# A change to a kernel

A Trainium2 kernel in raw Bass. Each change is traced through the code before it is run; then its result is given, and at the end why.

## The inputs

From the reference program:

~~~python
kernel_name = 'mk_decoder_postln_d1_seqx_r4_5dc5e0'
~~~

The reference program's inputs, by name, type and shape:

~~~text
x: float32 [4, 512, 256]
ctx_512: float32 [4, 512, 128]
L0_attn_emb_weight: float32 [32, 16]
L0_attn_qkv_w: float32 [3072, 256]
L0_attn_o_w: float32 [256, 1024]
L0_xattn_Wk: float32 [256, 256]
L0_xattn_bk: float32 [256]
L0_xattn_Wq: float32 [256, 256]
L0_xattn_bq: float32 [256]
L0_xattn_Wv: float32 [256, 256]
L0_xattn_bv: float32 [256]
L0_xattn_Wck: float32 [128, 256]
L0_xattn_bck: float32 [256]
L0_xattn_Wcq: float32 [256, 256]
L0_xattn_bcq: float32 [256]
L0_xattn_Wcv: float32 [128, 256]
L0_xattn_bcv: float32 [256]
L0_xattn_Wp: float32 [256, 256]
L0_xattn_bp: float32 [256]
L0_ffn_W1: float32 [256, 64]
L0_ffn_b1: float32 [64]
L0_ffn_W2: float32 [64, 8]
L0_ffn_b2: float32 [8]
L0_ffn_Wa: float32 [8, 256, 1024]
L0_ffn_Wb: float32 [8, 1024, 256]
~~~

## The kernel

This version passes the check below. Parts that the changes do not touch are left out, as marked.

~~~python
from contextlib import ExitStack
import numpy as np
import concourse.bass as bass
from concourse import mybir
from concourse.alu_op_type import AluOpType as ALU
ACT = mybir.ActivationFunctionType
AX = mybir.AxisListType
F32, F16, I32 = mybir.dt.float32, mybir.dt.float16, mybir.dt.int32
P = 128
B, S, C, CC = 4, 512, 256, 128
NT = S // P
KC = C // P
# ... lines 13 to 16 left out
GROUPS = H2 // G2
CG = G2 * D2
# ... lines 19 to 37 left out
class Transposed:
# ... lines 39 to 43 left out
    def tensor(self, pe, ready, first=0, end=B):
        for n, (b, k) in list(enumerate(self.steps))[first * KC:end * KC]:
# ... lines 46 to 54 left out
    def scalar(self, act, first=0, end=B):
        for n, (b, k) in list(enumerate(self.steps))[first * KC:end * KC]:
# ... lines 57 to 59 left out
    def vector(self, dve, first=0, end=B):
        for n, (b, k) in list(enumerate(self.steps))[first * KC:end * KC]:
            bank, xs = self.banks[n % len(self.banks)], slice(b * S, (b + 1) * S)
            dve.wait_ge(self.sm["hi"], n + 1)
            dve.tensor_tensor(self.lo[:, k, xs], bank[:, :], self.hi[:, k, xs], ALU.subtract).then_inc(self.sm["out"], 1)
    def done(self, engine, end=B):
        engine.wait_ge(self.sm["out"], KC * end)
class LayerNorm:
    def __init__(self, nc, ctx, name, x_acc):
        self.sm = semaphores(nc, ctx, name, "stats aggr var root inv shift even odd")
# ... lines 70 to 87 left out
    def factors(self, dve, b):
        sm, own = self.sm, slice(b * NT, (b + 1) * NT)
        dve.wait_ge(sm["root"], b + 1)
        dve.reciprocal(self.rs[:, 2, own], self.rs[:, 1, own]).then_inc(sm["inv"], 1)
        dve.wait_ge(sm["inv"], b + 1)
        dve.scalar_tensor_tensor(self.rs[:, 3, own], self.mv[:, own, 0], -1.0, self.rs[:, 2, own], ALU.mult, ALU.mult
                                 ).then_inc(sm["shift"], 1)
    def even(self, engine, b):
        engine.wait_ge(self.sm["shift"], b + 1)
        for t in range(b * NT, (b + 1) * NT, 2):
            engine.tensor_scalar(self.x[t], self.x[t], self.mv[:, t, 0:1], self.rs[:, 2, t:t + 1], ALU.subtract, ALU.mult
# ... lines 99 to 107 left out
QK_AT, CQ_AT, CK_AT = 0, KC * GROUPS * P, KC * GROUPS * P + KC * C
# ... lines 109 to 127 left out
def product(pe, out, parts, first=True, last=True):
    steps = [s for wh, wl, xh, xl in parts for s in ((wh, xh), (wl, xh), (wh, xl))]
    for i, (w, x) in enumerate(steps):
# ... lines 131 to 136 left out
def store_cross(sp, second, halves2, c, halves):
    row = 2 * S
    for i in range(2):
        at = 2 * (c // 2 * 2 + i) * P * row + c % 2 * CG * row + S
        sp.dma_start(bass.AP(halves2.tensor, at, [[row, CG], [P * row, 2], [1, S]]), halves[i * CG:(i + 1) * CG, :, :]
                     ).then_inc(second.sm["st_cross"], DMA)
def move_queries(engine, second, halves2, u, q):
    row = 2 * S
    part, pairs = P * row, 2 * row
    for i in range(2):
        o, at = i * P // 2, 2 * u * part + i * CG // 2 * row
        qd = q[o:o + 3 * D2, :, :, :].rearrange("p h x s -> p (h x s)")
        engine.dma_start(qd[0:2 * D2], bass.AP(halves2.tensor, at, [[pairs, D2], [part, 2], [1, pairs]])
                         ).then_inc(second.sm["moved"], DMA)
        engine.dma_start(qd[2 * D2:], bass.AP(halves2.tensor, at, [[pairs, D2], [1, pairs]])).then_inc(second.sm["moved"], DMA)
def move_keys(engine, second, halves2, u, k):
    row = 2 * S
    part, pairs = P * row, 2 * row
    for i in range(2):
        o, at = i * P // 2, 2 * u * part + (CG + i * CG // 2) * row
        kd = k[o:o + 3 * D2, :, :, :].rearrange("p h x s -> p (h x s)")
        engine.dma_start(kd[0:2 * D2], bass.AP(halves2.tensor, at, [[pairs, D2], [0, 2], [1, pairs]])
                         ).then_inc(second.sm["moved"], DMA)
        engine.dma_start(kd[2 * D2:], bass.AP(halves2.tensor, at + part, [[pairs, D2], [1, pairs]])
                         ).then_inc(second.sm["moved"], DMA)
def attention_1(nc, io, x_acc, xhi, xlo, ident, second, lines32, lines16, far_lines, halves2):
    with ExitStack() as ctx:
# ... lines 164 to 190 left out
        ps = [sb(f"ps{h}", [P, S]) for h in range(2)]
# ... lines 192 to 196 left out
        bank_s, bank_m, bank_e = ([bank(f"{n}{i}") for i in range(2)] for n in "sme")
# ... lines 198 to 211 left out
        bank_br = [*bank_m, bank_a]
        UNITS = PAIRS * B
        SLOTS = UNITS + 4
        LAST = UNITS - 2
        MOVES = 13
        TURN2, CONTEXT2, SELF2, QUERIES2, KEYS2 = (0, 1), 2, 3, 4, 5
        def out_banks(u, qb):
            return bank_s if u >= LAST and qb % 2 == 1 else bank_e
# ... lines 220 to 310 left out
        def tensor(pe):
# ... lines 312 to 314 left out
            for i, to in enumerate((*bank_s, bank_a, *bank_m, *bank_s)):
# ... lines 316 to 319 left out
            def proj_qk(u, i):
# ... lines 321 to 333 left out
                for n, (w, x, k) in enumerate(steps):
                    mm = pe.matmul(bank_a[:, :], w[:, k, o:o + P], x[:, k, xs], start=n == 0, stop=n == len(steps) - 1)
                mm.then_inc(sm["pe_a"], 1)
            def proj_v(u):
                pe.wait_ge(sm["dve_a"], 2 * u + 2)
                o = u % PAIRS * W_UNIT + 2 * P
                for t in range(NT):
                    tok = slice(u // PAIRS * S + t * P, u // PAIRS * S + (t + 1) * P)
                    steps = [(x, w, k) for k in range(KC) for x, w in ((xhi, whi), (xhi, wlo), (xlo, whi))]
                    for n, (x, w, k) in enumerate(steps):
# ... lines 344 to 346 left out
            def maximum(u, qb):
# ... lines 348 to 354 left out
                for h in range(2):
                    pe.matmul(bank_m[h][:, :], n[h * D1:(h + 1) * D1, 0, qb * P:(qb + 1) * P], n[h * D1:(h + 1) * D1, 2, ::-1],
# ... lines 357 to 387 left out
            def sums(u):
# ... lines 389 to 395 left out
                else:
                    pe.wait_ge(sm["dve_x"], 4 * u if u <= LAST else 4 * u - 1)
# ... lines 398 to 404 left out
            def project_out(u, qb):
# ... lines 406 to 411 left out
                if n == 4 * LAST + 1:
                    pe.wait_ge(sm["act_s"], 8 * UNITS)
                elif n > 4 * LAST + 1:
                    pe.wait_ge(sm["dve_e1"], n - 1 - 4 * LAST)
# ... lines 416 to 419 left out
                for n, (i, w) in enumerate(((0, wohi), (0, wolo), (1, wohi))):
# ... lines 421 to 426 left out
            def bridge(e):
# ... lines 428 to 446 left out
                else:
                    pe.wait_ge(sm["dve_br"], TURN2[1] + 1)
                    at = [QK_AT + c * GROUPS * P if e == SELF2 else CQ_AT + c * C for c in range(KC)]
                    mm = product(pe, to[:, :], [(second.whi[:, o:o + P], second.wlo[:, o:o + P], xhi[:, c, 0:S], xlo[:, c, 0:S])
                                                for c, o in enumerate(at)])
# ... lines 452 to 481 left out
        def scalar(act):
# ... lines 483 to 506 left out
            for i, (to, frm) in enumerate(((line_r[:, 0:S], bank_s[0]), (line_r[:, S:], bank_s[1]), (line_near, bank_a))):
                act.wait_ge(sm["st_pe"], i + 1)
                act.activation(to, frm[0:H1, :], ACT.Copy).then_inc(sm["st_ev"], 1)
            for kb in range(NT):
                act.wait_ge(sm["st_pe"], kb + 4)
                act.activation(far_st[:, kb, 0, :], (*bank_m, *bank_s)[kb][0:H1, :], ACT.Copy).then_inc(sm["st_ev"], 1)
# ... lines 513 to 560 left out
            for t in range(SLOTS):
                for i in range(NT):
# ... lines 563 to 587 left out
                    if 0 <= t - 4 < LAST:
# ... lines 589 to 597 left out
        def vector(dve):
            turned.vector(dve, 0, 1)
            def split_w(n):
                k, cut = w_cuts[n]
                dve.wait_ge(sm["wsa"], n + 1)
                dve.scalar_tensor_tensor(wlo[:, k, cut], wst[n], WS, whi[:, k, cut], ALU.mult, ALU.subtract).then_inc(sm["wsb"], 1)
            def split_wo():
                dve.wait_ge(sm["woa"], 1)
                dve.scalar_tensor_tensor(wolo[:, :, :], wost[:, :, :], WS, wohi[:, :, :], ALU.mult, ALU.subtract
                                         ).then_inc(sm["wob"], 1)
            def split_w2(n):
                dve.wait_ge(sm["w2_hi"], n + 1)
                dve.scalar_tensor_tensor(second.wlo[:, W2_CUTS[n]], w2_raw, WS, second.whi[:, W2_CUTS[n]], ALU.mult, ALU.subtract
                                         ).then_inc(sm["w2_lo"], 1)
            def bridge(e):
                frm = bank_br[e % 3][:, :]
                dve.wait_ge(sm["act_br"], e + 1)
                if e in TURN2:
                    k = e - TURN2[0]
                    dve.tensor_tensor(xlo[:, k, 0:S], frm, xhi[:, k, 0:S], ALU.subtract).then_inc(sm["dve_br"], 1)
                elif e == CONTEXT2:
                    dve.tensor_tensor(second.clo[:, 0:S], frm, second.chi[:, 0:S], ALU.subtract).then_inc(sm["dve_br"], 1)
                else:
                    to, o = {SELF2: (second.nat, 0), QUERIES2: (second.natc, GROUPS), KEYS2: (natk, GROUPS + GROUPS // 2)}[e]
                    dve.scalar_tensor_tensor(to[:, 1, :], frm, second.bias[:, o:o + 1], to[:, 0, :], ALU.add, ALU.subtract
                                             ).then_inc(second.sm["dve_self" if e == SELF2 else "dve_cross"], 1)
            def low_sum(h):
                dve.wait_ge(sm["act_ps"], 2 * UNITS - 1 + h)
                dve.tensor_tensor(psh[h][:, 1, :], ps[h][:, :], psh[h][:, 0, :], ALU.subtract).then_inc(sm["dve_lo"], 1)
            split_w(0)
            split_w(1)
            for kb in range(NT):
                dve.wait_ge(sm["st_ev"], 2 * kb + 4)
                dve.tensor_tensor(far_st[:, kb, 1, :], (*bank_m, *bank_s)[kb][0:H1, :], far_st[:, kb, 0, :], ALU.subtract
                                  ).then_inc(sm["st_ev"], 1)
            def low(u, i):
                n = nat[u % 2]
                dve.wait_ge(sm["act_a"], 2 * u + 1 + i)
                dve.tensor_tensor(n[:, 2 * i + 1, :], bank_a[:, :], n[:, 2 * i, :], ALU.subtract).then_inc(sm["dve_a"], 1)
            def maximum(u, qb):
# ... lines 638 to 641 left out
                for h in range(2):
# ... lines 643 to 645 left out
                    dve.tensor_tensor_reduce(junk[h][:, :], bank_m[h][:, :], rtile[:, u % 3, h, qb * P:qb * P + S], 1.0,
                                             -3e38, ALU.add, ALU.max, mx[u % 2][:, qb, h:h + 1]).then_inc(sm["dve_b"], 1)
            def add_bias(u, j):
                kb, h = divmod(j, 2)
                first, end, at = near_columns(kb)
# ... lines 651 to 653 left out
                dve.tensor_tensor(bank_s[h][:, first:end], bank_s[h][:, first:end],
                                  near[:, u % PAIRS * 2 + h, at:at + end - first], ALU.add).then_inc(sm["dve_s"], 1)
            def low_o(u):
                dve.wait_ge(sm["act_o"], u + 1)
                dve.scalar_tensor_tensor(a16[u % 2][:, 1, :], bank_o[:, :], 1 / WS, a16[u % 2][:, 0, :], ALU.mult, ALU.subtract
# ... lines 659 to 664 left out
            def add_out(u, qb):
                dve.wait_ge(sm["pe_e0"], 4 * u + qb + 1)
                dve.wait_ge(sm["dve_r"], u + 1)
                if u % PAIRS > 0 and u <= LAST:
                    dve.wait_ge(sm["pool_x"], 4 * u - 3 + qb)
                if u > LAST:
                    dve.wait_ge(sm["dve_e1"], 4 * (u - 1 - LAST) + qb + 1)
                o = (u // PAIRS * NT + qb) * C
                dve.scalar_tensor_tensor(x_acc[:, o:o + C], out_banks(u, qb)[0][:, 0:C], r[u % 2][:, 0, qb:qb + 1], x_acc[:, o:o + C],
                                         ALU.mult, ALU.add).then_inc(sm["dve_x"], 1)
                if u >= LAST:
                    dve.wait_ge(sm["pe_e1"], 4 * u + qb + 1)
                    dve.wait_ge(sm["dve_x"], 4 * u + qb + 1)
                    dve.scalar_tensor_tensor(x_acc[:, o:o + C], out_banks(u, qb)[1][:, 0:C], r[u % 2][:, 1, qb:qb + 1], x_acc[:, o:o + C],
                                             ALU.mult, ALU.add).then_inc(sm["dve_e1"], 1)
            for t in range(SLOTS):
                for i in range(NT):
# ... lines 682 to 706 left out
                    if t == 11 and i == 1:
                        dve.wait_ge(sm["cst2"], 4 * DMA)
                        dve.tensor_scalar(second.bias[:, :], second.braw[:, :], WS, None, ALU.mult).then_inc(sm["bias"], 1)
# ... lines 710 to 719 left out
        def gpsimd(pool):
# ... lines 721 to 731 left out
            def low_sum(u, h):
                pool.wait_ge(sm["act_ps"], 2 * u + h + 1)
                pool.tensor_tensor(psh[h][:, 1, :], ps[h][:, :], psh[h][:, 0, :], ALU.subtract).then_inc(sm["pool_lo"], 1)
# ... lines 735 to 740 left out
            for t in range(SLOTS + 1):
                for i in range(NT):
                    u = t - 4 if i > 0 else t - 5
                    if 0 <= u < LAST:
# ... lines 745 to 758 left out
def attention_2_and_experts(nc, io, x_acc, xhi, xlo, ident, second, halves2, out):
    with ExitStack() as ctx:
# ... lines 761 to 769 left out
        ps = semaphores(nc, ctx, "post", "pe_y act_y pe_w dve_w stats aggr var root inv scaled pe_x act_x total dve_lo")
        rt = semaphores(nc, ctx, "rt", "ld one pe act v")
        ex = semaphores(nc, ctx, "ex", "wa0 wa1 wb0 wb1 first hi lo pe_up act_h hh hl pe_down acc "
                                       "stats aggr var root inv normed stored")
# ... lines 774 to 794 left out
        bank_m, bank_s = ([bank(f"{n}{i}") for i in range(3)] for n in "ms")
# ... lines 796 to 799 left out
        pv3, ps3, pr3 = sb("p_mv", [P, B * NT, 2]), sb("p_st", [P, B * NT, 6]), sb("p_rs", [P, 3, B * NT])
        tile = [x_acc[:, n * C:(n + 1) * C] for n in range(B * NT)]
        totals, pooled = sb("totals", [P, KC, B]), sb("pooled", [P, KC, B])
        w1, b1, w2 = sb("w1", [P, KC, RH]), sb("b1", [RH, 1]), sb("w2", [RH + 1, E])
        ht, one = sb("ht", [RH + 1, B]), sb("one", [B, P])
        ahead, place, number = sb("ahead", [B, E, E]), sb("place", [B, TOPK, E]), sb("number", [B, E])
        own = sb("own", [B, B, TOPK])
        top, p, den = sb("top", [B, 2]), sb("p", [B, E]), sb("den", [B, 2])
        gt, eq, rank, sel = sb("gt", [B, E, E]), sb("eq", [B, E, E]), sb("rank", [B, E]), sb("sel", [B, TOPK, E])
        pick, best, tot = sb("pick", [B, 2, TOPK, E]), sb("best", [B, 2, TOPK]), sb("tot", [B, 2])
        spread = sb("spread", [B, 2, B, TOPK])
        wbc, chosen = sb("wbc", [P, B * TOPK]), sb("chosen", [1, B * TOPK], I32)
        loads = ((w1[:, :, :], io["W1"].rearrange("(k p) h -> p k h", p=P)), (b1[:, :], io["b1"]), (w2[:, :], io["W2b"]),
                 (ahead[:, :, :], io["ahead"]), (place[:, :, :], io["place"]), (number[:, :], io["number"]),
                 (own[:, :, :], io["own"]))
        HALF = KC * FF
        raw = [vy[:, i * 2 * HALF:(i + 1) * 2 * HALF] for i in range(2)]
        q12, pt16 = (t.rearrange(f"p {d} -> p ({d})") for t, d in ((qk[:, :, :, :, :], "a h x s"), (pts[:, :, :, :], "a h s")))
        ewhi = [second.cx[:, :, :].rearrange("p a s -> p (a s)"), q12[:, 0:2 * HALF], halves(pt16, 0, 2 * HALF)]
        ewlo = [halves(flat, 0, 2 * HALF), q12[:, 2 * HALF:], halves(pt16, 2 * HALF, 2 * HALF)]
        hid = [t.rearrange("p (f s) -> p f s", f=FT) for t in
               [second.held[:, i * FT * S:(i + 1) * FT * S] for i in range(2)] +
               [halves(pt16, (4 + 2 * i) * HALF, FT * S) for i in range(2)]]
        hh, hl = [hid[0], hid[2]], [hid[1], hid[3]]
        hs = second.early[:, 4 * S:].bitcast(F32)
        h = [hs[:, i * S:(i + 1) * S] for i in range(4)]
        up = [*bank_m, bank_s[0]]
        down = [bank_s[1 + t % 2][:, 0:C] for t in range(NT)]
        st, mv, rs = sb("st", [P, B * NT, 6]), sb("mv", [P, B * NT, 2]), sb("rs", [P, 3, B * NT])
# ... lines 829 to 844 stand in the diff
        CUT = 2 * HALF // CUTS
        UNITS_E = B * TOPK
        ROUNDS = FT + 3
        SLOTS = range(2, UNITS_E + 3)
        def post_at(n, steps):
            for b, parts in enumerate(steps):
                if n in parts:
                    return b, parts.index(n)
            return None, 0
        def late_bank(b, i):
            return bank_m[1 + i] if b == LATE else (bank_a, bank_o)[i]
        def order_of_bank_a():
            for n in CLOCK:
                for x in range(2):
                    u, i = unit_at(n, TURN[x])
                    if u is not None:
                        yield "turn", 2 * u + x
                for name, first, least in (("cross", CROSS, 2), ("self", SELF, 1), ("rows", ROWS_AT, 0)):
                    u, i = unit_at(n, first)
                    if u is not None and u >= least:
                        yield name, u
                for name, steps in (("turn y", TURN_Y), ("product", PRODUCT), ("turn x", TURN_X)):
                    b, i = post_at(n, steps)
                    if b is not None:
                        yield name, 2 * b + i
        def unit_at(n, first, steps=1):
            u, i = divmod(n - first, SLOT)
# ... lines 872 to 882 left out
        before = dict(zip(uses[1:], uses))
# ... lines 884 to 889 left out
        def sync(sp):
# ... lines 891 to 925 left out
            sp.wait_ge(ps["act_y"], KC * (LATE + 1))
# ... lines 927 to 945 left out
        def tensor(pe):
# ... lines 947 to 999 left out
            def maximum(u, i):
# ... lines 1001 to 1006 left out
                for h in range(2):
# ... lines 1008 to 1010 left out
                    mm[h] = pe.matmul(bank_m[j % 3][:, 0:keys], q[u % 3][o:o + ROW_M, pair, x, qb * P:(qb + 1) * P],
                                      k[u % 3][o:o + ROW_M, pair, x, 0:keys], start=True, stop=x == 1)
                if x == 0:
                    for n in range(2):
                        for h in range(2):
                            j, o = 32 * u + 2 * i + h, h * FAR
                            mm[h] = pe.matmul(bank_m[j % 3][:, qb * P:(qb + 1) * P], identm[o:o + FAR, n, :],
# ... lines 1018 to 1075 left out
            def turn_x(b, c, to):
                pe.wait_ge(ps["scaled"], NT * (b + 1))
# ... lines 1078 to 1080 left out
            def route(r, part, to):
                first, n = ROUTED[r][0], ROUTED[r][1] - ROUTED[r][0]
                if part == 0:
                    pe.wait_ge(rt["act"], 3 * r + 1)
                    if r == 0:
                        pe.wait_ge(rt["ld"], len(loads) * DMA)
                        pe.wait_ge(rt["one"], 2)
                    for c in range(KC):
                        mm = pe.matmul(to[0:RH, 16:16 + n], w1[:, c, :], pooled[:, c, first:first + n], start=c == 0, stop=c == KC - 1)
                elif part == 1:
                    pe.wait_ge(rt["act"], 3 * r + 2)
                    mm = pe.matmul(to[0:n, 32:32 + E], ht[:, 0:n], w2[:, :], start=True, stop=True)
                else:
                    pe.wait_ge(rt["v"], STEPS * r + STEPS - 2)
                    mm = pe.matmul(to[:, 64:64 + 2 * n * TOPK], one[0:n, :], spread[0:n, :, 0:n, :], start=True, stop=True)
                mm.then_inc(rt["pe"], 1)
            def upward(u, f):
                c3, b = u % TOPK, u // TOPK
                if f == 0:
# ... lines 1100 to 1102 left out
                    if u == 0:
                        pe.wait_ge(rt["v"], STEPS)
                        pe.wait_ge(ps["dve_w"], 2 * (LATE + 1))
# ... lines 1106 to 1110 left out
                for i, (w, m, c) in enumerate(steps):
# ... lines 1112 to 1114 left out
            def downward(u, t, part):
# ... lines 1116 to 1121 left out
                for i, (a, w, f) in list(enumerate(steps))[13 * part:13 + 13 * part]:
# ... lines 1123 to 1128 left out
            for n in CLOCK:
                u, i = unit_at(n, MAX, SLOT)
                if u is not None:
                    maximum(u, i)
                u, i = unit_at(n, SCORE, SLOT)
# ... lines 1134 to 1138 left out
                for x in range(2):
                    u, i = unit_at(n, TURN[x])
                    if u is not None:
                        turn_back(u, x)
                u, i = unit_at(n, CROSS, 2)
                if u is not None and u > 1 and (u % 2 == 0 or i == 0):
                    project_cross(u, i)
                u, i = unit_at(n, SELF, 2)
                if u is not None and u > 0:
                    project_self(u, i)
                u, i = unit_at(n, ROWS_AT)
                if u is not None:
                    rows(u)
                b, i = post_at(n, TURN_Y)
                if b is not None:
                    bank_a_free(pe, "turn y", 2 * b + i)
                    turn_y(b, i, bank_a)
                b, i = post_at(n, PRODUCT)
                if b is not None:
                    bank_a_free(pe, "product", 2 * b + i)
                    product_y(b, i, bank_a)
                b, i = post_at(n, TURN_X)
                if b is not None:
                    bank_a_free(pe, "turn x", 2 * b + i)
                    turn_x(b, i, bank_a)
                if n in LATE_PRODUCT:
                    product_y(LATE, LATE_PRODUCT.index(n), late_bank(LATE, LATE_PRODUCT.index(n)))
                if n in (FIRST, SECOND, SPREAD):
                    if n == FIRST:
                        pe.wait_ge(sm["dve_b"], 32 * UNITS)
                    route(0, (FIRST, SECOND, SPREAD).index(n), bank_m[0])
                u, i = unit_at(n, VALUE, SLOT)
                if u is not None and i % 2 == 0:
                    pv(u, i // 2)
                if 0 <= n - UP0 < 3:
                    upward(0, n - UP0)
            LAST = B - 1
            for slot in SLOTS:
                for n in range(ROUNDS):
# ... lines 1178 to 1191 stand in the diff
                        turn_x(LATE, 0, bank_a)
                    if (slot, n) == (4, 1):
                        turn_x(LATE, 1, bank_o)
                    if (slot, n) == (4, 4):
                        pe.wait_ge(ps["dve_lo"], KC * LAST - 1)
                        turn_x(LAST, 0, bank_a)
                    if (slot, n) == (4, 5):
                        pe.wait_ge(ps["dve_lo"], KC * LAST)
                        turn_x(LAST, 1, bank_o)
                    if (slot, n) == (4, 8):
                        pe.wait_ge(ps["dve_lo"], KC * B)
                        route(1, 0, bank_a)
                    if (slot, n) == (5, 0):
                        route(1, 1, bank_a)
                    if (slot, n) == (5, 3):
                        route(1, 2, bank_a)
                    u = slot - 3
                    if u >= 0 and n < 2 * NT:
                        downward(u, n // 2, n % 2)
        def scalar(act):
            act.wait_ge(sm["st_cross"], 4 * DMA)
            act.wait_ge(sm["st_self"], DMA)
            move_keys(act, second, halves2, 0, k[0])
            def make(n):
                b, part = fill(n)
                frm, xs = bank_s[n % 3], slice(b * S, (b + 1) * S)
                act.wait_ge(sm["pe_f"], n + 1)
# ... lines 1219 to 1265 left out
            def root_y(b, count=1):
                own_t = slice(b * NT, (b + count) * NT)
                act.wait_ge(ps["var"], b + count)
                act.activation(pr3[:, 1, own_t], pr3[:, 0, own_t], ACT.Sqrt, scale=0.25).then_inc(ps["root"], count)
# ... lines 1270 to 1272 left out
            def route(r, part, frm):
                first, n = ROUTED[r][0], ROUTED[r][1] - ROUTED[r][0]
                if part == 0:
                    act.wait_ge(ps["total"], KC * (first + n))
                    act.activation(pooled[:, :, first:first + n], totals[:, :, first:first + n], ACT.Copy, scale=0.5 / S
                                   ).then_inc(rt["act"], 1)
                elif part == 1:
                    act.wait_ge(rt["pe"], 3 * r + 1)
                    if r == 0:
                        act.wait_ge(rt["ld"], len(loads) * DMA)
                    act.activation(ht[0:RH, 0:n], frm[0:RH, 16:16 + n], ACT.Tanh, bias=b1[:, :]).then_inc(rt["act"], 1)
                else:
                    act.wait_ge(rt["v"], STEPS * r + 2)
                    act.activation(p[0:n, :], frm[0:n, 32:32 + E], ACT.Exp, bias=top[0:n, 1:2]).then_inc(rt["act"], 1)
# ... lines 1287 to 1312 left out
            for n in CLOCK:
                for x in range(2):
                    u, i = unit_at(n, COPY[x])
                    if u is not None:
                        out_of_bank(u, x)
                u, i = unit_at(n, SCORE, SLOT)
                if u is not None:
                    exponential(u, 2 * i)
                    exponential(u, 2 * i + 1)
                if 0 <= n - FILL < FILLS:
                    make(n - FILL)
                if 0 < n - FILL < B:
                    norm.root(act, n - FILL)
                if 1 < n - FILL <= B:
                    norm.odd(act, n - FILL - 1)
                u, i = unit_at(n, ROWS_AT)
                if u is not None:
                    rows(u)
                u, i = unit_at(n, SELF + 1)
                if u is not None and u > 0:
                    high_self(u)
                u, i = unit_at(n, CROSS + 1)
                if u is not None and u > 1:
                    high_cross(u)
                b, i = post_at(n - 1, TURN_Y)
                if b is not None:
                    turned_y(b, i, bank_a)
                if n in ROOT:
                    root_y(ROOT.index(n))
# ... lines 1342 to 1349 stand in the diff
                    root((slot // TOPK - 2) * NT, NT)
                for n in range(ROUNDS):
                    u = slot - 3
                    if u == UNITS_E - 1 and n < 2 * NT and n % 2 == 1:
                        root(LAST * NT + n // 2, 1)
                    u = slot - 1
                    if 0 < u < UNITS_E and n < 2 * CUTS and n % 2 == 0:
                        split(u, n // 2)
                    u = slot - 2
                    if 0 <= u < UNITS_E:
                        if 1 <= n <= FT:
# ... lines 1361 to 1369 stand in the diff
                    if (slot, n) in ((4, 1), (4, 2)):
                        turned_x(LATE, n - 1, (bank_a, bank_o)[n - 1])
                    if (slot, n) in ((4, 5), (4, 6)):
                        turned_x(LAST, n - 5, (bank_a, bank_o)[n - 5])
                    if (slot, n) == (4, 7):
                        route(1, 0, bank_a)
                    if (slot, n) == (4, 10):
                        route(1, 1, bank_a)
                    if (slot, n) == (5, 0):
                        route(1, 2, bank_a)
        def vector(dve):
            dve.memset(bank_o[:, :], 0.0).then_inc(sm["cleared"], 1)
            dve.memset(ht[RH:RH + 1, :], 1.0).then_inc(rt["one"], 1)
            def make(n):
                b, part = fill(n)
                frm, xs = bank_s[n % 3], slice(b * S, (b + 1) * S)
                if part < 3:
                    hi, lo = (chi[:, xs], clo[:, xs]) if part == 0 else (xhi[:, part - 1, xs], xlo[:, part - 1, xs])
                    dve.wait_ge(sm["act_f"], n + 1)
                    dve.tensor_tensor(lo, frm[:, :], hi, ALU.subtract).then_inc(sm["dve_f"], 1)
            def low_self(u):
                dve.wait_ge(sm["act_self"], u)
                dve.scalar_tensor_tensor(nat[:, 1, :], bank_a[:, :], bias[:, u % GROUPS:u % GROUPS + 1], nat[:, 0, :],
                                         ALU.add, ALU.subtract).then_inc(sm["dve_self"], 1)
            def low_cross(u):
                dve.wait_ge(sm["act_cross"], u - 1)
                o = cross_bias(u)
                dve.scalar_tensor_tensor(natc[:, 1, :], bank_a[:, :], bias[:, o:o + 1], natc[:, 0, :],
                                         ALU.add, ALU.subtract).then_inc(sm["dve_cross"], 1)
            def maximum(u, i):
# ... lines 1400 to 1403 left out
                for h in range(2):
                    j, to = 32 * u + 2 * i + h, h * G2 + pair * 2 + x
                    dve.wait_ge(sm["pe_b"], j + 1)
                    dve.tensor_reduce(mx[u % 2][:, qb, to:to + 1], bank_m[j % 3][:, 0:keys], AX.X, ALU.max
                                      ).then_inc(sm["dve_b"], 1)
            def negative(u):
                dve.wait_ge(sm["dve_b"], 32 * u + 32)
                if u > 0:
                    dve.wait_ge(sm["pe_rows"], u)
                dve.tensor_scalar(mx16[:, :, :], mx[u % 2][:, :, :], -1 / MAXROW, None, ALU.mult).then_inc(sm["dve_n"], 1)
            def weigh(u, x):
                back = bank_a[:, :].rearrange("p (a d) -> p a d", d=2 * D2)
                dve.wait_ge(sm["pe_t"], 2 * u + x + 1)
                dve.reciprocal(r[x][:, :], back[:, :, D2]).then_inc(sm["dve_r"], 1)
                dve.wait_ge(sm["dve_r"], 2 * u + x + 1)
                if u > 0:
                    dve.wait_ge(sm["pool_y"], u)
                dve.tensor_tensor(ys[x][:, :, :], back[:, :, 0:D2], r[x][:, :].unsqueeze(2).to_broadcast([P, NT * G2, D2]),
                                  ALU.mult).then_inc(sm["dve_y"], 1)
            def add_y(b, i, frm):
                dve.wait_ge(ps["pe_w"], 2 * b + i + 1)
                dve.wait_ge(sm["added"], b + 1)
                o = (b * NT + 2 * i) * C
                dve.tensor_tensor(x_acc[:, o:o + 2 * C], frm[:, :], x_acc[:, o:o + 2 * C], ALU.add).then_inc(ps["dve_w"], 1)
            def spread_y(b, t):
                n = b * NT + t
                dve.wait_ge(ps["dve_w"], 2 * b + t // 2 + 1)
                dve.bn_stats(ps3[:, n, :], tile[n]).then_inc(ps["stats"], 1)
                dve.wait_ge(ps["stats"], n + 1)
                dve.bn_aggr(pv3[:, n, :], ps3[:, n, :]).then_inc(ps["aggr"], 1)
                if t == NT - 1:
                    dve.wait_ge(ps["aggr"], n + 1)
                    dve.tensor_scalar(pr3[:, 0, n + 1 - NT:n + 1], pv3[:, n + 1 - NT:n + 1, 1], EPS, None, ALU.add
                                      ).then_inc(ps["var"], 1)
            def invert_y(b, count=1):
# ... lines 1439 to 1444 stand in the diff
                dve.tensor_reduce(totals[:, c, b:b + 1], frm[:, :], AX.X, ALU.add).then_inc(ps["total"], 1)
                dve.scalar_tensor_tensor(xlo[:, c, xs], frm[:, :], 0.5, xhi[:, c, xs], ALU.mult, ALU.subtract
                                         ).then_inc(ps["dve_lo"], 1)
            done = [0]
            def then(ins):
                done[0] += 1
                ins.then_inc(rt["v"], 1)
                dve.wait_ge(rt["v"], done[0])
            def route(r, part, frm):
                first, n = ROUTED[r][0], ROUTED[r][1] - ROUTED[r][0]
                if part == 1:
                    dve.wait_ge(rt["pe"], 3 * r + 3)
                    o, m = first * TOPK, n * TOPK
                    then(dve.tensor_scalar(wbc[:, o:o + m], frm[:, 64:64 + m], 1 / WS, None, ALU.mult))
                    then(dve.tensor_copy(chosen[:, o:o + m], frm[0:1, 64 + m:64 + 2 * m]))
                    assert done[0] == STEPS * (r + 1)
                    return
                dve.wait_ge(rt["pe"], 3 * r + 2)
                then(dve.tensor_reduce(top[0:n, 0:1], frm[0:n, 32:32 + E], AX.X, ALU.max))
                then(dve.tensor_scalar(top[0:n, 1:2], top[0:n, 0:1], -1.0, None, ALU.mult))
                dve.wait_ge(rt["act"], 3 * r + 3)
                then(dve.tensor_reduce(den[0:n, 0:1], p[0:n, :], AX.X, ALU.add))
                then(dve.reciprocal(den[0:n, 1:2], den[0:n, 0:1]))
                then(dve.tensor_scalar(p[0:n, :], p[0:n, :], den[0:n, 1:2], None, ALU.mult))
                mine, other = p[0:n, :].unsqueeze(2).to_broadcast([n, E, E]), p[0:n, :].unsqueeze(1).to_broadcast([n, E, E])
                then(dve.tensor_tensor(gt[0:n, :, :], other, mine, ALU.is_gt))
                then(dve.tensor_tensor(eq[0:n, :, :], other, mine, ALU.is_equal))
                then(dve.tensor_tensor(eq[0:n, :, :], eq[0:n, :, :], ahead[0:n, :, :], ALU.mult))
                then(dve.tensor_tensor(gt[0:n, :, :], gt[0:n, :, :], eq[0:n, :, :], ALU.add))
                then(dve.tensor_reduce(rank[0:n, :], gt[0:n, :, :], AX.X, ALU.add))
                then(dve.tensor_tensor(sel[0:n, :, :], rank[0:n, :].unsqueeze(1).to_broadcast([n, TOPK, E]), place[0:n, :, :],
                                       ALU.is_equal))
                for i, what in enumerate((p, number)):
                    then(dve.tensor_tensor(pick[0:n, i, :, :], sel[0:n, :, :], what[0:n, :].unsqueeze(1).to_broadcast([n, TOPK, E]),
                                           ALU.mult))
                    then(dve.tensor_reduce(best[0:n, i, :], pick[0:n, i, :, :], AX.X, ALU.add))
                then(dve.tensor_reduce(tot[0:n, 0:1], best[0:n, 0, :], AX.X, ALU.add))
                then(dve.reciprocal(tot[0:n, 1:2], tot[0:n, 0:1]))
                then(dve.tensor_scalar(best[0:n, 0, :], best[0:n, 0, :], tot[0:n, 1:2], None, ALU.mult))
                for i in range(2):
                    then(dve.tensor_tensor(spread[0:n, i, 0:n, :], own[0:n, 0:n, :],
                                           best[0:n, i, :].unsqueeze(1).to_broadcast([n, n, TOPK]), ALU.mult))
            def split_first(c):
                part = slice(c * CUT, (c + 1) * CUT)
                if c == 0:
                    dve.wait_ge(sm["act_f"], FILLS)
                    dve.wait_ge(ps["pe_w"], 2 * (LATE + 1))
                if c % (CUTS // 2) == 0:
                    dve.wait_ge(ex["wa0" if c == 0 else "wb0"], DMA)
                dve.tensor_scalar(ewhi[0][:, part], raw[0][:, part], WS, None, ALU.mult).then_inc(ex["first"], 1)
                dve.wait_ge(ex["first"], c + 1)
                dve.scalar_tensor_tensor(ewlo[0][:, part], raw[0][:, part], WS, ewhi[0][:, part], ALU.mult, ALU.subtract
                                         ).then_inc(ex["lo"], 1)
            def split(u, c):
                c3, part = u % TOPK, slice(c * CUT, (c + 1) * CUT)
                dve.wait_ge(ex["hi"], CUTS * (u - 1) + c + 1)
                dve.scalar_tensor_tensor(ewlo[c3][:, part], raw[u % 2][:, part], WS, ewhi[c3][:, part], ALU.mult, ALU.subtract
                                         ).then_inc(ex["lo"], 1)
            def low(u, f):
                dve.wait_ge(ex["hh"], FT * u + f + 1)
                dve.tensor_tensor(hl[u % 2][:, f, :], h[f % 4], hh[u % 2][:, f, :], ALU.subtract).then_inc(ex["hl"], 1)
            def add_down(u, t):
# ... lines 1507 to 1510 left out
                dve.scalar_tensor_tensor(x_acc[:, o:o + C], down[t], wbc[:, u:u + 1], x_acc[:, o:o + C], ALU.mult, ALU.add
# ... lines 1512 to 1520 left out
            def normalise(first, count):
                dve.wait_ge(ex["root"], first + count)
                dve.reciprocal(rs[:, 2, first:first + count], rs[:, 1, first:first + count]).then_inc(ex["inv"], count)
                dve.wait_ge(ex["inv"], first + count)
                for n in range(first, first + count):
                    dve.tensor_scalar(tile[n], tile[n], mv[:, n, 0:1], rs[:, 2, n:n + 1], ALU.subtract, ALU.mult
                                      ).then_inc(ex["normed"], 1)
            for n in CLOCK:
                u, i = unit_at(n, MAX, SLOT)
                if u is not None:
                    maximum(u, i)
                    if i == SLOT - 1:
                        negative(u)
                if 0 < n - FILL < B:
                    norm.statistics(dve, n - FILL)
                if 1 < n - FILL <= B:
                    norm.factors(dve, n - FILL - 1)
                if 0 <= n - FILL < FILLS:
                    make(n - FILL)
                for x in range(2):
                    u, i = unit_at(n, TURN[x])
                    if u is not None:
                        weigh(u, x)
                u, i = unit_at(n, SELF + 2)
                if u is not None and u > 0:
                    low_self(u)
                u, i = unit_at(n, CROSS + 2)
                if u is not None and u > 1:
                    low_cross(u)
                b, i = post_at(n - 1, PRODUCT)
                if b is not None:
                    add_y(b, i, bank_a)
                for t in range(2):
                    b, i = post_at(n - 2 - t, PRODUCT)
                    if b is not None:
                        spread_y(b, 2 * i + t)
                    if n - 3 - t in LATE_PRODUCT:
                        spread_y(LATE, 2 * LATE_PRODUCT.index(n - 3 - t) + t)
                if n - 2 in LATE_PRODUCT:
# ... lines 1560 to 1565 stand in the diff
                if n in (SECOND + 1, SPREAD + 1):
                    route(0, (SECOND + 1, SPREAD + 1).index(n), bank_m[0])
                if 0 <= n - SPLIT0 < CUTS:
                    split_first(n - SPLIT0)
            LAST = B - 1
            for slot in SLOTS:
                for n in range(ROUNDS):
                    u = slot - 1
                    if 0 < u < UNITS_E and n < 2 * CUTS and n % 2 == 1:
                        split(u, n // 2)
                    u = slot - 2
                    if 0 <= u < UNITS_E and 3 <= n:
                        low(u, n - 3)
                    u = slot - 3
                    if u >= 0 and n < 2 * NT and n % 2 == 1:
                        add_down(u, n // 2)
                        if u % TOPK == TOPK - 1:
                            spread_of(u // TOPK * NT + n // 2)
                        if u == UNITS_E - 1:
# ... lines 1585 to 1592 stand in the diff
                    if (slot, n) == (3, 4):
                        invert_y(LATE, 2)
                    if (slot, n) in ((4, 1), (4, 2)):
                        low_x(LATE, n - 1, (bank_a, bank_o)[n - 1])
                    if (slot, n) in ((4, 5), (4, 6)):
                        low_x(LAST, n - 5, (bank_a, bank_o)[n - 5])
                    if (slot, n) == (5, 0):
                        route(1, 0, bank_a)
                    if (slot, n) == (5, 4):
                        route(1, 1, bank_a)
        def gpsimd(pool):
            pool.memset(one[:, :], 1.0).then_inc(rt["one"], 1)
            for b in range(1, B):
                norm.even(pool, b)
            for b in range(B):
                pool.memset(v[b][:, :, :, D2:], 1.0).then_inc(sm["fixed"], 1)
                pool.wait_ge(sm["fixed"], b + 1)
            pool.wait_ge(sm["ld_out"], 3 * DMA)
            pool.tensor_tensor(vb[:, :], bvs[:, 0, :], bvs[:, 1, :], ALU.add).then_inc(sm["vb"], 1)
            for b in range(B):
                if b > 0:
                    pool.wait_ge(sm["dve_f"], 3 * b)
                part = x_acc[:, b * NT * C:(b + 1) * NT * C].rearrange("p (t c) -> p t c", t=NT)
                pool.tensor_tensor(part, part, bp[:, :].unsqueeze(1).to_broadcast([P, NT, C]), ALU.add).then_inc(sm["added"], 1)
            def keep_past(u, kb):
                pool.wait_ge(sm["act_s"], 32 * u + G2 * kb + G2)
                block = pt[kb][:, :, kb * P:(kb + 1) * P]
                pool.affine_select(block, block, [[0, G2], [1, P]], ALU.is_ge, 0.0, 0, -1).then_inc(sm["pool_sel"], 1)
            def add_up(u):
                b, o = u // GROUPS, u % GROUPS * CG
                pool.wait_ge(sm["dve_y"], 2 * u + 2)
                yt = [ys[x][:, :, :].rearrange("p (t h) d -> p t (h d)", t=NT) for x in range(2)]
                pool.tensor_tensor(y[:, b * NT:(b + 1) * NT, o:o + CG], yt[0], yt[1], ALU.add).then_inc(sm["pool_y"], 1)
            def move_rows(u):
                pool.wait_ge(sm["act_rows"], u + 1)
                for h in range(2):
                    o = ROW_M + h * FAR
                    pool.dma_start(q[u % 3][o:o + 1, :, :, :].rearrange("p h x s -> p (h x s)"), hr[h * G2:(h + 1) * G2, :]
                                   ).then_inc(sm["row"], DMA)
            def scale_x(b, t):
                n = b * NT + t
                pool.wait_ge(ps["inv"], b + 1)
                pool.tensor_scalar(tile[n], tile[n], pv3[:, n, 0:1], pr3[:, 2, n:n + 1], ALU.subtract, ALU.mult
                                   ).then_inc(ps["scaled"], 1)
            for n in CLOCK:
                u, i = unit_at(n, SCORE + 1, 8)
                if u is not None and i % 2 == 0:
                    keep_past(u, i // 2)
                u, i = unit_at(n, ROWS_AT)
                if u is not None:
                    move_rows(u)
# ... lines 1644 to 1652 stand in the diff
        sync(nc.sync)
        tensor(nc.tensor)
        scalar(nc.scalar)
        vector(nc.vector)
        gpsimd(nc.gpsimd)
        nc.all_engine_barrier()
def decoder_layer(nc, io, out):
    nc.disable_value_cache = True
    lines32 = nc.dram_tensor("lines32", (H1, S), F32, kind="Internal").ap()
    lines16 = nc.dram_tensor("lines16", (H1, LINE), F16, kind="Internal").ap()
    far_lines = nc.dram_tensor("far_lines", (NT, 2, H1, S), F16, kind="Internal").ap()
    halves2 = nc.dram_tensor("halves2", (B * GROUPS, 2, P, 2 * S), F16, kind="Internal").ap()
    with ExitStack() as ctx:
        x_acc = ctx.enter_context(nc.sbuf_tensor("x_acc", [P, B * NT * C], F32))
        ident = ctx.enter_context(nc.sbuf_tensor("ident", [P, P], F32))
        with ExitStack() as halves:
            xhi = halves.enter_context(nc.sbuf_tensor("xhi", [P, KC, B * S], F16))
            xlo = halves.enter_context(nc.sbuf_tensor("xlo", [P, KC, B * S], F16))
            second = Second(nc, halves, x_acc)
            attention_1(nc, io, x_acc, xhi, xlo, ident, second, lines32, lines16, far_lines, halves2)
            attention_2_and_experts(nc, io, x_acc, xhi, xlo, ident, second, halves2, out)
def bucket_lines():
    offset = np.arange(LINE) - (S - 1)
    half, exact = BUCKETS // 2, BUCKETS // 4
    far = np.abs(offset)
    coeff = (half - exact) / np.log(MAX_DIST / exact)
    distant = exact + (np.log(np.maximum(far, 1).astype(np.float32) / np.float32(exact)) * np.float32(coeff)).astype(np.int32)
# ... lines 1680 to 1742 left out
~~~

## The check

Each version is built for the chip and then run in the instruction-level simulator with its race detector on. The run must end, and the outputs must be finite and agree with the reference within bounds. A version can fail by a data race, a semaphore race, a deadlock, NaN or inf, wrong values, a read of memory that it has not written, or a refusal by the build. The simulator fills memory that was never written with NaN and refuses most reads of bytes that still belong to an earlier tile. The race detector takes semaphore waits and drains, with what follows from them, as order. Queue order serves between TensorE's matmuls and transposes, except in the row-tile case below; on another engine it does not order a compute instruction's write after an earlier compute instruction's read, whatever the distance. It also counts as data races, when nothing orders them, two engines on one PSUM bank and 32-partition quadrant, reads included; two matmuls from different row tiles of one tiling mode into one bank and quadrant; and two Pool instructions in which different Q7 cores both read or both write the same 16 partitions, the cores being counted from each operand's start partition. A wait on an engine's compute instruction covers its earlier compute instructions. Most reads of SBUF or PSUM bytes last written under another tensor's name are refused, padding included.

## Change 1, to the kernel above

~~~diff
--- before.py
+++ after.py
@@ -829,16 +829,17 @@
         UNITS = GROUPS * B
         SLOT = 16
         CLOCK = range(SLOT // 2, SLOT * (UNITS + 4) + 1)
-        CROSS, SELF, MAX, ROWS_AT, SCORE, VALUE, COPY, TURN, ADD = -13, -7, 16, 33, 38, 42, (49, 57), (60, 63), 64
+        CROSS, SELF, MAX, ROWS_AT, SCORE, VALUE, COPY, TURN, ADD = -13, -9, 16, 33, 38, 42, (49, 57), (61, 63), 64
         FILL = 12
         FAR = P // 2
         MOVES = 8
         ROW_M = 3 * D2
         ROWS = ROW_M + 1
         TURN_Y, PRODUCT, ROOT, TURN_X = (
-            [(118, 134), (214, 230), (264, 266)], [(150, 166), (242, 246)], (173, 251), [(182, 198), (258, 262)])
+            [(122, 138), (234, 236), (264, 266)], [(154, 170), (242, 245)], (187, 250), [(202, 218), (258, 261)])
+        SCALE = (194, 252)
         LATE_PRODUCT, LATE = (276, 278), 2
-        POOLED, FIRST, SECOND, SPREAD, SPLIT0, UP0 = 270, 272, 274, 279, 283, 299
+        POOLED, FIRST, SECOND, SPREAD, SPLIT0, UP0 = 268, 272, 273, 277, 288, 299
         ROUTED = ((0, 2), (2, 4))
         STEPS = 22
         CUTS = 4
@@ -1178,14 +1179,14 @@
                     u = slot - 2
                     if 0 <= u < UNITS_E and n < FT and (u > 0 or n > 2):
                         upward(u, n)
-                    if (slot, n) == (2, 1):
+                    if (slot, n) == (2, 4):
                         pe.wait_ge(sm["dve_y"], 2 * UNITS)
                         turn_y(LAST, 0, bank_a)
-                    if (slot, n) == (2, 2):
+                    if (slot, n) == (2, 5):
                         turn_y(LAST, 1, bank_o)
-                    if (slot, n) == (2, 6):
+                    if (slot, n) == (2, 8):
                         product_y(LAST, 0, bank_a)
-                    if (slot, n) == (2, 7):
+                    if (slot, n) == (2, 9):
                         product_y(LAST, 1, bank_o)
                     if (slot, n) == (4, 0):
                         pe.wait_ge(ps["dve_w"], 2 * B)
@@ -1342,8 +1343,9 @@
                 b, i = post_at(n - 1, TURN_X)
                 if b is not None:
                     turned_x(b, i, bank_a)
-                if n in (POOLED, FIRST + 1, SECOND + 2):
-                    route(0, (POOLED, FIRST + 1, SECOND + 2).index(n), bank_m[0])
+                for i, at in enumerate((POOLED, FIRST, SECOND + 1)):
+                    if n == at:
+                        route(0, i, bank_m[0])
             LAST = B - 1
             for slot in SLOTS:
                 if slot >= 6 and slot % TOPK == 0:
@@ -1361,9 +1363,9 @@
                             gelu(u, n - 1)
                         if 2 <= n <= FT + 1:
                             high(u, n - 2)
-                    if (slot, n) == (2, 2):
+                    if (slot, n) == (2, 5):
                         turned_y(LAST, 0, bank_a)
-                    if (slot, n) == (2, 3):
+                    if (slot, n) == (2, 6):
                         turned_y(LAST, 1, bank_o)
                     if (slot, n) == (3, 3):
                         root_y(LATE, 2)
@@ -1439,6 +1441,11 @@
                 own_t = slice(b * NT, (b + count) * NT)
                 dve.wait_ge(ps["root"], b + count)
                 dve.reciprocal(pr3[:, 2, own_t], pr3[:, 1, own_t]).then_inc(ps["inv"], count)
+            def scale_x(b, t):
+                n = b * NT + t
+                dve.wait_ge(ps["inv"], b + 1)
+                dve.tensor_scalar(tile[n], tile[n], pv3[:, n, 0:1], pr3[:, 2, n:n + 1], ALU.subtract, ALU.mult
+                                  ).then_inc(ps["scaled"], 1)
             def low_x(b, c, frm):
                 xs = slice(b * S, (b + 1) * S)
                 dve.wait_ge(ps["act_x"], KC * b + c + 1)
@@ -1560,6 +1567,8 @@
                     add_y(LATE, LATE_PRODUCT.index(n - 2), late_bank(LATE, LATE_PRODUCT.index(n - 2)))
                 if n - 1 in ROOT:
                     invert_y(ROOT.index(n - 1))
+                if 0 <= n - SCALE[1] < NT:
+                    scale_x(1, n - SCALE[1])
                 b, i = post_at(n - 1, TURN_X)
                 if b is not None:
                     low_x(b, i, bank_a)
@@ -1585,8 +1594,8 @@
                             normalise(LAST * NT + n // 2, 1)
                     if slot >= 6 and slot % TOPK == 0 and n == 2:
                         normalise((slot // TOPK - 2) * NT, NT)
-                    if (slot, n) in ((2, 7), (2, 8)):
-                        add_y(LAST, n - 7, late_bank(LAST, n - 7))
+                    if (slot, n) in ((2, 9), (2, 10)):
+                        add_y(LAST, n - 9, late_bank(LAST, n - 9))
                     if slot == 3 and n < 2:
                         spread_y(LAST, 2 * n)
                         spread_y(LAST, 2 * n + 1)
@@ -1644,9 +1653,8 @@
                 u, i = unit_at(n, ADD)
                 if u is not None:
                     add_up(u)
-                for b in range(LATE):
-                    if 0 <= n - ROOT[b] - 5 < NT:
-                        scale_x(b, n - ROOT[b] - 5)
+                if 0 <= n - SCALE[0] < NT:
+                    scale_x(0, n - SCALE[0])
             for b in (LATE, B - 1):
                 for t in range(NT):
                     scale_x(b, t)
~~~

### Trace

1. Hunks, in order.
 - Constants: `SELF` -7 to -9, `TURN` (60,63) to (61,63), new ticks for `TURN_Y, PRODUCT, ROOT, TURN_X`, new `SCALE = (194, 252)`, and new `POOLED, SECOND, SPREAD, SPLIT0`. These touch bank_a, bank_m and the schedules of PE, Scalar, Vector and Pool.
 - PE: `turn_y(LAST)` moves to (2,4),(2,5) and `product_y(LAST)` to (2,8),(2,9).
 - Scalar: `route(0, i)` runs at 268, 272, 274. `turned_y(LAST)` moves to (2,5),(2,6).
 - Vector: a new `scale_x` writes x_acc tiles and increments `ps["scaled"]`. It is called for b=1 at ticks 252..255.
 - Vector: `add_y(LAST)` moves to (2,9),(2,10).
 - Pool: `scale_x` for b=0 only, at 194..197. LATE and LAST stay in the tail.

2. Sizes. `SLOT = 16`. The ticks up to 303 and `store_cross`'s two CG-row halves of a 128-partition tile fit GROUPS = 4 and UNITS = 16. `CLOCK = range(SLOT // 2, SLOT * (UNITS + 4) + 1)` therefore runs 8..320. The start, 8, depends on SLOT alone.

3. New `scale_x` on Vector. Could `scaled` be met by the wrong increments? PE waits `NT * (b + 1)`: 4 for b=0, 8 for b=1. Vector's b=1 increments follow `add_y(1, ...)`, which waits `pe_w` 3 and 4. Those come from PE products at 242 and 245, after PE's b=0 waits at 202 and 218. Pool's LATE increments wait `inv` 3, which is given by `invert_y(LATE, 2)` at (3,4), behind Vector's four scales on its own queue. That call also needs `var` 4, hence the LAST product, hence PE past its waits of 8. Each wait has one possible set of increments, so this closes.

4. Operands of that `scale_x`. `dve.wait_ge(ps["inv"], b + 1)` covers the reciprocal and, through `root` and `var`, the bn_aggr outputs in `pv3`. bn_stats read the tile before `stats` was waited on, so the in-place write follows that read by semaphore. Both pointer scalars are fp32 [P,1] in SBUF, which the Trainium skill's page on scalar operands allows (two pointer scalars must share a dtype). Legal.

5. Order of b=1. Products at 242, 245; add_y at 243, 246; spread_y at 244, 245, 247, 248; root at 250; inverse at 251; scale 252..255; turn_x at 258, 261. Each producer's tick precedes its consumer's. For b=0: products 154, 170; last spread 173; root 187; inverse 188; Pool scale 194..197; turn_x 202, 218. Both ascend.

6. Routing. Scalar part 0 at 268 needs `total` 4, and low_x(1,1) is at Vector tick 262. PE part 0 at 272 waits `dve_b` 512, whose last maximum is at 271. Scalar part 1 at 272 waits `rt["pe"]` 1. PE part 1 is at 273. Vector `route(0, 0)` at 274 gives `v` 2, scalar part 2 at 274 answers with act 3, and Vector goes on to 22-2 = 20. PE spreads at 277 on `v` 20, and Vector reads at 278. Each hand-over on bank_m[0] has a semaphore and no producer's tick comes after its consumer's, so there is no cycle and no bank conflict.

7. Tail slot 2. PE writes bank_a at (2,4) and bank_o at (2,5). Scalar reads at (2,5),(2,6). PE products are at (2,8),(2,9) and Vector adds at (2,9),(2,10). ROUNDS is FT + 3, and `normalise`'s index tests already use n up to 7. FT is in a left-out line, but the 26-step halves of `downward` (13 per part, steps over f) fit 3*FT - less than 8 would not, so n = 10 should exist if FT is 8 (26 would need another count). FT itself is not printed. The later `spread_y(LAST)` at slot 3 keeps its order.

8. bank_a by tick modulo 16 in the steady state: rows 1, cross 3-4, self 7-8 (evicted 8 and 9), turn y/product/turn x at 10, turns 13 and 15. For 234 and 236: self 15 is at 231-232 with low_self at 233, and turns of unit 11 are at 237, 239. Positions 242, 245, 258, 261 follow rows at 241 and 257, and no cross or self unit is left. `order_of_bank_a` lists kinds in the order in which PE issues them inside a tick. The steady state is sound.

9. The ends of `CLOCK` for the moved `SELF`. PE runs
 `u, i = unit_at(n, SELF, 2)` / `if u is not None and u > 0: project_self(u, i)`.
 `unit_at` does `divmod(n - first, SLOT)`. For unit 1 the two steps fall at n = 16 - 9 = 7 (i = 0) and n = 8 (i = 1). Does tick 7 exist? `CLOCK` begins at 8. At n = 8, divmod(17, 16) = (1, 1). So `project_self(1, 0)` is never issued, while `project_self(1, 1)` is. Under the old -7 the steps fell at 9 and 10. Unit 2 has n = 23, 24 and unit 15 has n = 231, 232, both whole. Only unit 1 loses its first step.

10. What i = 0 carries. `project_self`'s body is left out. The printed `product(pe, out, parts, first=True, last=True)` takes parts and first/last marks. `bridge` builds the same projection from `for c, o in enumerate(at)` over KC = 2 chunks. `project_cross` skips i = 1 for odd units, whose keys contract CC = 128 in one chunk. These lines point to i being the chunk of the contraction, with i = 0 opening the accumulation group. Then unit 1's queries and keys lose channels 0..127, and the remaining matmuls run without a start flag. The Trainium skill's PSUM page states that such a matmul adds where a written bit is set and overwrites where it is clear, with no error raised.

11. Does this hang? `high_self(1)` runs at `SELF + 1`, n = 8, which is inside CLOCK. `low_self(1)` at n = 9 waits `act_self` 1. If the PE increment sits on the closing step, i = 1, every count is still met. That line is left out.

12. Does it race on bank_a? `("self", 1)` also drops out of `order_of_bank_a`, since n = 7 is not visited, so ("cross", 2) at 19 has no predecessor to wait for. Vector read bank_a in `low_self(1)` at tick 9. Vector's `maximum` at tick 16 stands behind that read in its queue. PE needs `dve_b` to reuse one of three bank_m tiles from j = 3 on, at tick 17, if the left-out wait of `maximum` is the usual bank release. That orders the write at 19 after the read, so no clear race follows.

13. Weighing. The new Vector `scale_x` closes on `inv` and the `pe_w` chain, and the route and tail moves close as well. The certain fault is unit 1's missing first projection step, since `CLOCK` starts one tick too late for `SELF = -9`. Its likeliest show is finite but wrong scores for heads of unit 1 in batch 0. A refused accumulate onto an earlier tensor's PSUM bytes, or a hang if the increment sits on i = 0, is less likely. The forecast is wrong values.

Verdict before the run: it gives wrong values (chance of passing: 7 in 100).

### Result

The version read memory that it had not written, or went out of bounds.

~~~text
RuntimeError: Attempt to read data for psum tensor a2_a (id: 15) accessed memory that's potentially conflicting with
  - a1_e0 (line 167, 
~~~

## Trying a fix

Step 9 found the fault: `SELF = -9` puts unit 1's opening projection at tick 7, before `CLOCK` begins at 8. The message fits step 10: `a2_a`, likely the name of `bank_a`, is read over bytes still credited to `a1_e0`. The message is cut after "(line 167, ". Starting the clock at 7 supplies the step.

~~~diff
--- before.py
+++ after.py
@@ -829,5 +829,5 @@
         UNITS = GROUPS * B
         SLOT = 16
-        CLOCK = range(SLOT // 2, SLOT * (UNITS + 4) + 1)
+        CLOCK = range(SLOT // 2 - 1, SLOT * (UNITS + 4) + 1)
         CROSS, SELF, MAX, ROWS_AT, SCORE, VALUE, COPY, TURN, ADD = -13, -9, 16, 33, 38, 42, (49, 57), (61, 63), 64
         FILL = 12
~~~

Tick 7 now issues `project_self(1, 0)` before `project_self(1, 1)` at 8, and `order_of_bank_a` lists `("self", 1)` again. No other printed schedule has work at 7: `CROSS` gives remainder 4, `SELF + 1` gives unit 0, and the other units are negative. The end stays 320. The remaining risks are left-out loops over `CLOCK` and a later fault in the moved routing or tail that this early stop hid. A pass is likely. Chance of passing: 85 in 100.

The patched version passed the check.

The run confirms that beginning at tick 7 suffices for the check; it shows neither who opens the group, which rests on left-out lines, nor chip behaviour, as the patched version was not run on a chip. The patch cures the fault and gives up nothing. In the forecast, "the other units are negative" is false: `CROSS + 1` and `CROSS + 2` give unit 1 with remainders 3 and 2, and `SELF + 2` gives unit 0 with remainder 14, all past the one step of these calls.

## Why change 1 failed

The rule is that the clock must start no later than the first step of the first unit that an offset serves. For `SELF` that is unit 1, by `u > 0`, so the start has to be at most 16 - 9 = 7. Under -7 that step fell inside the range.

A chip would be harmed too: the first step of unit 1's projection is lost, with the silent outcome of step 10 if that step opens the group (not run).

The trace in hindsight. Steps 9 and 10 reached the real cause. Step 13 then ranked the symptom wrongly: it took "finite but wrong scores" as likeliest and put "A refused accumulate onto an earlier tensor's PSUM bytes" as less likely.

The check states that "Most reads of SBUF or PSUM bytes last written under another tensor's name are refused, padding included". What was missing was who had last written `bank_a`. Within `CLOCK`, `if u is not None and u > 0` for self, `u > 1` for cross and `ROWS_AT` 33 leave unit 1's self projection as the first use. No earlier tick of that loop could have put those bytes under the new name, so the refusal comes before any value is compared.

Step 7's argument from 26 steps to FT = 8 is false too, since room for 26 steps sets no lower bound on FT; that n = 10 exists is shown by the scalar line `if (slot, n) == (4, 10):`, which the passing kernel already needs.

To carry over. When an offset in a tick schedule moves earlier, compute the first unit's first step against the start of the clock range. If a dropped step opens a PSUM accumulation, ask who last wrote that bank, since the check refuses most reads of bytes last written under another tensor's name before wrong values can show.
